# A change to a kernel

A Trainium2 kernel in raw Bass. Each change is traced through the code before it is run; then its result is given, and at the end why.

## The inputs

From the reference program:

~~~python
kernel_name = 'mk_adj_resnorm_d1_adj_128_269211'
_drawn_inputs = setup_inputs
def setup_inputs(seed: int = 0):
    np.random.seed(seed)
    _w = jnp.asarray
    def _rec_inputs():
        import jax
        import jax.numpy as jnp
        _gk = jax.random.key(seed)
        x = -9.806e-05 + 1 * jax.random.normal(jax.random.fold_in(_gk, 1), (8192, 128), jnp.float32)
        _a = jax.random.bernoulli(jax.random.fold_in(_gk, 2), 0.00390625, (8192, 8192))
        _a = jnp.logical_or(_a, jnp.eye(8192, dtype=bool))
        _af = _a.astype(jnp.float32)
        _af = _af * jax.random.uniform(jax.random.fold_in(_gk, 3), (8192, 8192), jnp.float32, 0.05, 1)
        adj = _af
        return x, adj
    x, adj = _rec_inputs()
    def _L0_gnn_setup():
        import jax, jax.numpy as jnp
        import numpy as np
        def _lap_mul(A, x):
            d = 1.0 / jnp.sqrt(jnp.sum(A, axis=-1))
            return d[:, None] * (A @ (d[:, None] * x))
        key = jax.random.key(seed)
        k1, k2, k3, k4, k5, k6 = jax.random.split(key, 6)
        N, D_IN, D_OUT = (4096, 128, 128)
        x = jax.random.normal(k1, (N, D_IN), dtype=jnp.float32)
        A = jax.random.uniform(k2, (N, N), dtype=jnp.float32)
        s1 = 1.0 / np.sqrt(D_IN)
        W1 = jax.random.uniform(k3, (D_IN, D_OUT), minval=-s1, maxval=s1, dtype=jnp.float32)
        b1 = jax.random.uniform(k4, (D_OUT,), minval=-s1, maxval=s1, dtype=jnp.float32)
        W2 = jax.random.uniform(k5, (D_IN, D_OUT), minval=-s1, maxval=s1, dtype=jnp.float32)
        b2 = jax.random.uniform(k6, (D_OUT,), minval=-s1, maxval=s1, dtype=jnp.float32)
        return {'x': x, 'A': A, 'W1': W1, 'b1': b1, 'W2': W2, 'b2': b2, 'sigma': 1, 'k': 4}
    _L0_gnn_all = _L0_gnn_setup()
    _L0_gnn_in = {k: v for k, v in _L0_gnn_all.items() if k in ('W1', 'b1', 'W2', 'b2', )}
    del _L0_gnn_all
    return {
        "x": x,
        "adj": adj,
        "L0_gnn_W1": _L0_gnn_in["W1"],
        "L0_gnn_b1": _L0_gnn_in["b1"],
        "L0_gnn_W2": _L0_gnn_in["W2"],
        "L0_gnn_b2": _L0_gnn_in["b2"],
    }
def setup_inputs(seed=0):
    import zlib
    import numpy as np
    out = dict(_drawn_inputs(seed))
    spreads = {}
    factors = {}
    for name, (base, spread) in spreads.items():
        noise = np.random.default_rng([zlib.crc32(name.encode()), seed]).standard_normal(out[name].shape)
        drawn = base * np.exp(spread * noise) if base else spread * noise
        out[name] = jnp.asarray(drawn.astype(out[name].dtype))
    for name, factor in factors.items():
        out[name] = (out[name] * factor).astype(out[name].dtype)
    return out
~~~

## The kernel

This version passes the check below. Parts that the changes do not touch are left out, as marked.

~~~python
import itertools
import numpy as np
import concourse.bass as bass
from concourse import mybir
from contextlib import ExitStack
F32 = mybir.dt.float32
F32R = mybir.dt.float32r
U32 = mybir.dt.uint32
ALU = mybir.AluOpType
ACT = mybir.ActivationFunctionType
AX = mybir.AxisListType.X
N, D, P = 8192, 128, 128
T = N // P
BC = 512
B = N // BC
TB = BC // P
KNN, TOP = 4, 8
GT = 8
G = T // GT
HB = 9
EC = 2 * BC
NE = N // EC
SQH = B // 2
SLOTS_A, SLOTS_B = 14, 4
# ... lines 25 to 38 stand in the diff
RESTS = 2
LIGHTS, HEAVIES = range(HB), range(HB, B)
LAST = (G - 1) * GT // TB
FIN = (0, 1, 9, 2, 10, 3, 11, 4, 5, 12, 6, 7, 13, 8, 14, 15)
FIN_AT = (24, 30, 36, 42, 49, 56, 62, 69, 75, 82, 89, 96, 103, 110, 116, 129)
OPEN_T, SUM_AFTER, ACC_AT = 6, 4, (9, 20, 40)
SLOT = TB * BC
PT = 2
# ... lines 47 to 53 stand in the diff
C_ID, C_WIN = 0, P
WIN = P + 2 * (SQH - 1)
C_E = C_WIN + WIN
C_MASK = C_E + SQH * P
C_ALL = C_MASK + 2
def constants():
    c = np.zeros((P, C_ALL), np.float32)
    c[:, C_ID:C_ID + P] = np.eye(P)
    c[:, C_WIN + 2 * (SQH - 1):C_WIN + 2 * SQH] = -0.5
    for k in range(SQH):
        c[2 * k:2 * k + 2, C_E + k * P:C_E + (k + 1) * P] = 1.0
    c[0::2, C_MASK] = 1.0
    c[1::2, C_MASK + 1] = 1.0
    return c
def held(b):
    return range(b - DEFER[b], b)
def plan_ab():
    loads, products, closed = [], [], {}
    for b in range(B):
        keep = [q for q in range(b + 1, B) if b in held(q)]
        low = list(range(b))
        high = [q for q in range(b + 1, B) if q not in keep]
        order = []
        while low or high:
            more_high = len(high) * (len(order) + 1) > 0 and len(high) >= len(low)
            order.append((high if more_high else low).pop(0))
        order += keep[::-1] + [b]
        loads.append(order)
    for b in range(B):
        on_arrival = [q for q in loads[b] if q < b]
        ahead = sum(q < b - 1 for q in loads[b][:AHEAD + 1])
        late = [] if b == 0 else [(b - 1, b - 1)] + [(r, b - 1) for r in reversed(held(b - 1))]
        products.append([(b, q) for q in on_arrival[:ahead]] + late + [(b, q) for q in on_arrival[ahead:]])
    products.append([(B - 1, B - 1)] + [(r, B - 1) for r in held(B - 1)])
    two = [(b, q) for b in ORDER_2 for q in range(b + 1, B) if b not in held(q)]
    return loads, products, two
def plan_tail():
    lights = [(b, h) for b in LIGHTS for h in range(LAST, B)]
    quads = [(HB, h) for h in range(OPEN_T)]
    for h in range(OPEN_T, LAST):
        quads += [lights.pop(0), (HB, h)]
    quads += [(HB, h) for h in range(LAST, B)]
    for b in HEAVIES[1:]:
        for h in range(B):
            if h in (B // 3, 2 * B // 3) and lights:
                quads.append(lights.pop(0))
            quads.append((b, h))
    return quads
def build(nc, x, at, W1, b1, W2, b2, consts, out, xs_dram, xh_dram, xl_dram, acc_dram):
    loads, products, two = plan_ab()
    one = [(b, q) for b in range(B) for q in loads[b]]
    n_one = len(one)
    tail = plan_tail()
    load_at = {bq: n for n, bq in enumerate(one)}
    flat = [bq for part_ in products for bq in part_]
    prod_at = {bq: n + 1 for n, bq in enumerate(flat)}
    closed = {b: max(prod_at[bq] for bq in flat if bq[0] == b) for b in range(B)}
    def left(n):
        b, q = one[n]
        if (b, q) not in prod_at:
            return n + 2
        return n + 3 if q < b else B * (q + 1) + AHEAD + 4
    n_slots = SLOTS_A + SLOTS_X + len(SLOTS_Y)
    slot_of, turn_of, before_of, now = [], [], [], [None] * n_slots
    uses = [0] * n_slots
# ... lines 119 to 130 stand in the diff
            k = next_slot(n, [*range(SLOTS_B), *range(SLOTS_A, SLOTS_A + SLOTS_X)])
        slot_of.append(k)
        before_of.append(now[k])
        uses[k] += 1
        turn_of.append(16 * uses[k])
        now[k] = n
    last_in = {}
    for n in range(n_one):
        last_in[slot_of[n]] = n
    ctx = ExitStack()
    with ctx:
        top_of = {"next": -(-nc.sbuf_base // 64) * 64}
        def sb(name, shape, dt=F32, at=None):
            if at is None:
                at = top_of["next"]
                top_of["next"] += -(-int(np.prod(shape[1:])) * 4 // 64) * 64
            top_of[name] = at
            return nc.alloc_sbuf_tensor_at(name, shape, dt, offset=at)
        def sem(name):
            return ctx.enter_context(nc.semaphore(name))
        R1 = sb("R1", [P, 2 * N])
        R2 = sb("R2", [P, N])
        ring = sb("ring", [P, SLOTS_B, TB, BC])
        zh = sb("zh", [P, N], F32R)
        zl = sb("zl", [P, N], F32R)
        sqn = sb("sqn", [P, 2, BC], F32R)
        sel = sb("sel", [P, SQH, P], F32R)
        zst = sb("zst", [P, 2, 2, P], F32R)
        ident = sb("ident", [P, P])
        w1 = sb("w1", [P, D])
        w2 = sb("w2", [P, D])
        b1r = sb("b1r", [P, D])
        b2r = sb("b2r", [P, D])
        masks = sb("masks", [P, 2])
        ones = sb("ones", [P, 1])
        rowsum = sb("rowsum", [P, T])
        dsc = sb("dsc", [P, T])
        sq = sb("sq", [P, T])
        d2s = sb("d2s", [P, T])
        sval_t = sb("sval_t", [P, T * KNN])
        tiny = sb("tiny", [P, 5, GT])
        xs = R1[:, 0:N].rearrange("p (t d) -> p t d", d=D)
        cache = sb("cache", [P, SLOTS_A - SLOTS_2, TB, BC], at=top_of["zh"])
        slots_a = [ring[:, k] for k in range(SLOTS_B)]
        slots_a += [R1[:, N + k * SLOT:N + (k + 1) * SLOT].rearrange("p (k c) -> p k c", c=BC) for k in range(2)]
        slots_a += [cache[:, k] for k in range(SLOTS_A - SLOTS_2)]
        slots_a += [R1[:, k * SLOT:(k + 1) * SLOT].rearrange("p (k c) -> p k c", c=BC) for k in (2, 3)]
        slots_a += [R2[:, b * BC:b * BC + SLOT].rearrange("p (k c) -> p k c", c=BC) for b in SLOTS_Y.values()]
        total = R1[:, N + 2 * SLOT:N + 3 * SLOT]
        tmp = R1[:, 2 * N - SLOT:2 * N]
        half = tmp[:, 0:2 * BC]
        part = tmp[:, 3 * BC:4 * BC]
        e_raw = tmp[:, 0:SQH * P]
        y = tmp[:, 0:BC]
        zn = tmp[:, BC:2 * BC].rearrange("p (j d) -> p j d", j=TB)
        window = tmp[:, 2 * BC:2 * BC + WIN]
        junk = tmp[:, 2 * BC + 256:2 * BC + 256 + P]
        z2 = tmp[:, 3 * BC:4 * BC]
        score = [R1[:, 0:N], R1[:, N:2 * N]]
        raw = [ring[:, :].rearrange("p s k c -> p (s k c)")[:, i * PIECE:(i + 1) * PIECE]
               .rearrange("p (k c) -> p k c", k=PT) for i in range(RAW)]
        over = top_of["ring"] + RAW * PIECE * 4
        ah = sb("ah", [P, SPLIT, PT, BC], F32R, at=over)
# ... lines 194 to 201 stand in the diff
        xg = cut(GT * D).rearrange("p (j d) -> p j d", j=GT)
        flush = cut(BC)
        top = cut(GT * TOP).rearrange("p (j m) -> p j m", j=GT)
        place = cut(GT * TOP).bitcast(U32).rearrange("p (j m) -> p j m", j=GT)
        pairs = cut(GT * 2).rearrange("p (j m) -> p j m", j=GT)
        dist = cut(GT * KNN).rearrange("p (j m) -> p j m", j=GT)
        near = cut(GT * KNN).rearrange("p (j m) -> p j m", j=GT)
        sval = sval_t[:, :].rearrange("p (t m) -> p t m", t=T)
        sidx = cut(T * KNN).bitcast(U32).rearrange("p (t m) -> p t m", t=T)
        assert at_[0] + GT * D <= N
        xgl = sb("xgl", [P, GT, D], F32R, at=top_of["R2"] + 4 * at_[0])
        xsh = sb("xsh", [P, T, D], F32R, at=top_of["zh"])
        xsl = sb("xsl", [P, T, D], F32R, at=top_of["zl"])
        over1 = top_of["R1"] + 4 * N
        ah_2 = [sb(f"ah_2{k}", [P, TB, BC], F32R, at=over1 + k * SLOT * 4) for k in range(2)]
        al_2 = [sb(f"al_2{k}", [P, TB, BC], F32R, at=top_of["R1"] + k * SLOT * 4) for k in range(2)]
        x_last = sb("x_last", [P, 2, 2, TB, D], F32R, at=over1 + 2 * SLOT * 4)
        def half_of_xs(part, q):
            if q >= B - 2:
                return x_last[:, q - (B - 2), part]
            return (xsh, xsl)[part][:, q * TB:(q + 1) * TB]
        spare = R2[:, (B - 1) * BC:B * BC]
        raw_t = [R1[:, k * SLOT:(k + 1) * SLOT].rearrange("p (k c) -> p k c", c=BC) for k in range(3)]
        for name, where in (("raw_sq", top_of["sqn"]), ("raw_z", top_of["zl"] + 3 * SLOT * 4),
                            ("raw_ring", top_of["ring"] + 3 * SLOT * 4)):
            raw_t.append(sb(name, [P, TB, BC], at=where)[:, :, :])
        def low_tile(t):
            return xsl[:, t] if t < (G - 2) * GT else xsh[:, t + GT]
        ah_t = [sb(f"ah_t{k}", [P, TB, BC], F32R, at=top_of["ring"] + k * SLOT * 4) for k in range(2)]
        al_t = [sb("al_t0", [P, TB, BC], F32R, at=top_of["ring"] + 2 * SLOT * 4),
                sb("al_t1", [P, TB, BC], F32R, at=top_of["R1"] + 3 * SLOT * 4)]
        bt = [N]
        def cut1(n):
            bt[0] += n
            return R1[:, bt[0] - n:bt[0]]
        gx = [cut1(TB * KNN * D).rearrange("p (j m d) -> p j m d", j=TB, m=KNN) for _ in range(2)]
        gs = [cut1(BC).rearrange("p (j d) -> p j d", j=TB) for _ in range(2)]
        yf = [cut1(BC) for _ in range(2)]
        xb = [cut1(BC).rearrange("p (j d) -> p j d", j=TB) for _ in range(2)]
        res = [cut1(BC).rearrange("p (j d) -> p j d", j=TB) for _ in range(2)]
        small = sb("small", [P, 2 * TB * (6 + 2 + 1 + 1)])
        ct = [0]
        def cut2(n):
# ... lines 245 to 284 left out
        copied = sem("copied")
# ... lines 286 to 297 left out
        seeded = sem("seeded")
# ... lines 299 to 330 left out
        var_ok = sem("var_ok")
        std_ok = sem("std_ok")
        shift_ok = sem("shift_ok")
        out_ok = sem("out_ok")
        s_out = [sem(f"s_out{k}") for k in range(2)]
        block = ctx.enter_context(nc.Block())
        class Link:
            def __init__(self, eng, own, base):
                self.eng, self.own, self.base, self.n = eng, own, base, 0
            def __call__(self, ins):
                self.n += 1
                ins.then_inc(self.own, 1)
                self.eng.wait_ge(self.own, self.base + self.n)
        def hold(eng):
            eng.sem_inc(gate, 1)
        def bcast(ap, n):
            return ap.unsqueeze(len(ap.shape)).to_broadcast(list(ap.shape) + [n])
        def refine(link, eng, r, y0, a, y1):
            link(eng.tensor_tensor(a, y0, y0, ALU.mult))
            link(eng.tensor_tensor(a, a, r, ALU.mult))
            hold(eng)
            link(eng.tensor_scalar(a, a, -0.5, 1.5, ALU.mult, ALU.add))
            link(eng.tensor_tensor(y1, y0, a, ALU.mult))
        def newton(link, r, root, y0, a, y1):
            link(nc.vector.reciprocal(y0, root))
            refine(link, nc.vector, r, y0, a, y1)
        blocks2 = list(ORDER_2)
        ends = list(itertools.accumulate(sum(r == b for r, q in two) for b in blocks2))
        halves = range(min(q for r, q in two), B)
        last_quad = {}
        filled = [b for b in blocks2 if any(r == b for r, q in two)]
        bank_2 = {b: ROW_BANKS[i % len(ROW_BANKS)] for i, b in enumerate(filled)}
        row_of_bank = {b: filled[i - len(ROW_BANKS)] for i, b in enumerate(filled) if i >= len(ROW_BANKS)}
        made = []
        for e in ends:
            made.append(max(e + 1, made[-1] + STEP_2 if made else 0))
        assert max(prod_at[r, q] for r, q in flat if q < 2 * TB) <= prod_at[B - 1, 2 * TB - 1]
        def free_of_stage_1(eng, k):
            m = last_in[k]
            eng.wait_ge(rows_added, (B - 1) * (m // B) + max(m % B, 1))
            if one[m] in prod_at:
                eng.wait_ge(prod1, prod_at[one[m]])
        for n, (b, q) in enumerate(two):
# ... lines 374 to 380 stand in the diff
        def rounds(k):
            return sum(i in ON_POOL for i in range(k))
        def wait_rounded(eng, g, k):
            if k in ON_POOL:
                eng.wait_ge(rounded_pool, rounds(NP) * g + rounds(k) + 1)
            else:
                eng.wait_ge(rounded, (NP - rounds(NP)) * g + k - rounds(k) + 1)
        def is_first(n):
            return isinstance(n, int) and n == 0
        n_light = [sum(b in LIGHTS for b in FIN[:f + 1]) for f in range(B)]
        n_heavy = [f + 1 - n_light[f] for f in range(B)]
        plain = [h >= LAST for b, h in tail]
        halved = [u for u in range(len(tail)) if not plain[u]]
        place_of = {u: n for n, u in enumerate(halved)}
        def wait_rest(eng, u, part_=RESTS - 1):
            if place_of[u] < BY_POOL:
                eng.wait_ge(al_pool, place_of[u] + 1)
            else:
                eng.wait_ge(al_dve, RESTS * (place_of[u] - BY_POOL) + part_ + 1)
        def wait_halves_free(eng, u):
            if place_of[u] >= 2:
                eng.wait_ge(prod_t, halved[place_of[u] - 2] + 1)
        def wait_yf(eng, f):
            if FIN[f] in LIGHTS:
                eng.wait_ge(yf_light, n_light[f])
            else:
                eng.wait_ge(yf_heavy, n_heavy[f])
        NP, LATE, LATE_IN, GAP = HB * PIECES, 10, 18, 5
        early, late = NP - LATE, LATE
        turn = [[[] for _ in range(NE)] for _ in range(GT)]
        for k in range(late):
            at_k = (2 * k + 1) * LATE_IN // (2 * late)
            turn[at_k // NE][at_k % NE].append((2, early + k))
        for k in range(early):
            at_k = 2 * NE + GAP + ((k + 1) * ((GT - 2) * NE - GAP) - 1) // early
            turn[at_k // NE][at_k % NE].append((1, k))
        turn_last = [[[bk for bk in cell if bk[0] == 2] for cell in row] for row in turn]
        for k in range(NP):
            at_k = 2 * NE + GAP + ((k + 1) * ((GT - 2) * NE - GAP) - 1) // NP
            turn_last[at_k // NE][at_k % NE].append((1, k))
        def is_last(g):
            return isinstance(g, int) and g == G - 1
        def pieces_at(g, j, c):
            table = turn_last if isinstance(g, int) and g == G - 1 else turn
            return [(back, k) for back, k in table[j][c] if not isinstance(g, int) or g >= back]
        def has_next(g, back, k):
            return not (isinstance(g, int) and g == G - 1 and back == 1 and k == NP - 1)
        @block.sync
        def _(sp):
            sp.dma_start(ident[:, :], consts[:, C_ID:C_ID + P]).then_inc(s_const, 16)
            sp.dma_start(e_raw, consts[:, C_E:C_E + SQH * P]).then_inc(s_const, 16)
            sp.dma_start(window, consts[:, C_WIN:C_WIN + WIN]).then_inc(s_const, 16)
            sp.dma_start(masks[:, :], consts[:, C_MASK:C_MASK + 2]).then_inc(s_const, 16)
            sp.dma_start(w1[:, :], W1).then_inc(s_const, 16)
            sp.dma_start(w2[:, :], W2).then_inc(s_const, 16)
            sp.dma_start(b1r[:, :], b1.partition_broadcast(P)).then_inc(s_const, 16)
            sp.dma_start(b2r[:, :], b2.partition_broadcast(P)).then_inc(s_const, 16)
            for n, (b, q) in enumerate(one + two):
# ... lines 439 to 445 stand in the diff
                    sp.wait_ge(rows_added, (B - 1) * (m // B) + max(m % B, 1))
                    if one[m] in prod_at:
# ... lines 448 to 453 stand in the diff
            sp.wait_ge(y_ok, B)
            sp.dma_start(xg, x[:, 0:GT]).then_inc(s_xn, 16)
            def group_loads(g, first):
                for k in range(NP):
                    ib, p = k // PIECES, k % PIECES
                    if not first or k >= RAW:
                        sp.wait_ge(rest, g * NP + (k - RAW + 1))
                    half = p % (TB // PT) * PT
                    src = at[ib, bass.ds(g * (GT // TB) + p // (TB // PT), 1), :, half:half + PT, :]
                    sp.dma_start(raw[k % RAW], src.rearrange("o p k c -> p (o k) c")).then_inc(ld_b[k % RAW], 16)
                    if k == RAW - 1:
                        sp.wait_ge(xg_ok, g + 1)
                        dst = xs_dram[bass.ds(g * GT * P, GT * P)]
                        sp.dma_start(dst.rearrange("(t p) d -> p t d", p=P), xg).then_inc(s_xg, 16)
                        dst = xh_dram[bass.ds(g, 1)].rearrange("o p t d -> p (o t) d")
                        sp.dma_start(dst, xgh[:, :, :].bitcast(F32)).then_inc(s_split, 16)
                        dst = xl_dram[bass.ds(g, 1)].rearrange("o p t d -> p (o t) d")
                        sp.dma_start(dst, xgl[:, :, :].bitcast(F32)).then_inc(s_split, 16)
                        sp.wait_ge(s_xg, 16 * (g + 1))
                        sp.dma_start(xg, x[:, bass.ds((g + 1) * GT, GT)]).then_inc(s_xn, 16)
            group_loads(0, True)
            with sp.Fori(1, G - 1) as g:
                group_loads(g, False)
            def load_t(u):
                b, h = tail[u]
                if u >= RAW_T and plain[u - RAW_T]:
                    sp.wait_ge(prod_t, u - RAW_T + 1)
                elif u >= RAW_T:
                    wait_rest(sp, u - RAW_T)
                sp.dma_start(raw_t[u % RAW_T], at[b, h]).then_inc(ld_t[u % RAW_T], 16)
            def load_xs(g):
                low = g if g < G - 2 else G - 1
                sp.dma_start(xsh[:, g * GT:(g + 1) * GT].bitcast(F32), xh_dram[g]).then_inc(s_xs[g], 16)
                dst = (xsl if g < G - 2 else xsh)[:, low * GT:(low + 1) * GT].bitcast(F32)
                sp.dma_start(dst, xl_dram[g]).then_inc(s_xs[g], 16)
            sp.wait_ge(s_split, 32 * (G - 1))
            sp.wait_ge(placed, T - 1)
            for g in range(2):
                load_t(g)
                sp.wait_ge(gram, NE * (T - 1) + g + 1)
                load_xs(g)
            load_t(2)
            sp.wait_ge(gram, NE * T)
# ... lines 497 to 499 left out
            sp.wait_ge(prodb, NP * (G - 1))
            load_t(5)
            for u in range(RAW_T, len(tail)):
                for g in range(3, G - 1):
                    if u == tail.index((HB, g * GT // TB)) - 1:
                        load_xs(g)
                for k, at_u in enumerate(ACC_AT):
                    if u == at_u:
                        sp.wait_ge(s_acc, 16 * HB * (G - 1))
                        lights = slice(k * HB // len(ACC_AT), (k + 1) * HB // len(ACC_AT))
                        cols = slice(lights.start * BC, lights.stop * BC)
                        sp.dma_start(acc[:, cols].rearrange("p (b c) -> p b c", c=BC),
# ... lines 512 to 514 left out
        def _(pe):
            pe.wait_ge(const_ok, 1)
            started = [0] * B
            def product(b, q):
# ... lines 519 to 521 left out
                pe.wait_ge(ld_a[slot_of[n]], turn_of[n])
# ... lines 523 to 525 left out
                for k in range(TB):
                    i = pe.matmul(PS[:, b % YB], xs[:, q * TB + k], slots_a[slot_of[n]][:, k],
# ... lines 528 to 536 left out
            for b in range(B):
                sums_at = len(products[b]) - (SUMS_EARLY if b == B - 1 else 0)
# ... lines 539 to 561 left out
                i.then_inc(zt, 1)
            def squares(pi):
                b = blocks2[pi]
                k = b % SQH
                pe.wait_ge(z2_ok, pi + 1)
                pe.matmul(PS[:, 6 + b // SQH], window[:, 2 * (SQH - 1 - k):2 * (SQH - 1 - k) + P], z2,
                          start=b in (0, B - 1), stop=b in (SQH - 1, B - 3)).then_inc(sqs, 1)
            pe.wait_ge(y_saved, B - 2)
            pe.wait_ge(sums_read, B)
            ends_of = {b: sum(r == b for r, q in two) for b in filled}
            assert made[B - 2] == len(two) - 1
            for n, (b, q) in enumerate(two):
                first, last = n == last_quad[b] - ends_of[b], n == last_quad[b] - 1
                bank = PS[:, bank_2[b]]
                if first and b == filled[1]:
                    pe.wait_ge(y_saved, b + 1)
                if first and b in row_of_bank:
                    pe.wait_ge(y_ok, blocks2.index(row_of_bank[b]) + 1)
                pe.wait_ge(xl_ok, q - halves[0] + 1)
                pe.wait_ge(rnd_2, n + 1)
                for k in range(TB):
                    pe.matmul(bank, half_of_xs(0, q)[:, k], ah_2[n % 2][:, k], start=first and k == 0, stop=False)
                    pe.matmul(bank, half_of_xs(1, q)[:, k], ah_2[n % 2][:, k], start=False, stop=False)
                pe.wait_ge(al_ok, n + 1)
                for k in range(TB):
                    i = pe.matmul(bank, half_of_xs(0, q)[:, k], al_2[n % 2][:, k],
                                  start=False, stop=last and k == TB - 1)
                i.then_inc(prod2, 1)
                for pi in range(B):
                    if n == made[pi] + 6:
                        squares(pi)
                    if n == made[pi] + 3:
                        z_transposed(pi)
                    if n == made[pi]:
                        z_raw(pi)
            def scores(g, j, c, first):
                par = j % 2
                if c == 0:
                    pe.wait_ge(st_ok, 2 * (GT * g + j) + 2)
                if first and j == 0:
                    pe.wait_ge(z2_ok, min(B, 2 * c + 4))
                    pe.wait_ge(zl_ok, min(B, 2 * c + 4))
                on_seed = is_seeded(first, j, c)
# ... lines 605 to 611 stand in the diff
                    pe.wait_ge(copied, c - 1)
                for h in range(2):
                    cc = 2 * c + h
                    bank = pair(first, j, c)[:, h]
                    cols = slice(cc * BC, (cc + 1) * BC)
                    pe.matmul(bank, zst[:, par, 0], zh[:, cols], start=not on_seed, stop=False, skip_group_check=True)
                    pe.matmul(bank, zst[:, par, 0], zl[:, cols], start=False, stop=False, skip_group_check=True)
                    i = pe.matmul(bank, zst[:, par, 1], zh[:, cols], start=False, stop=on_seed, skip_group_check=True)
                if not on_seed:
                    if first and j == 0 and c % (NE // 2) == 0:
                        pe.wait_ge(sqn_ok, 1 + c // (NE // 2))
                    for h in range(2):
                        cc = 2 * c + h
                        i = pe.matmul(pair(first, j, c)[:, h], sel[:, cc % SQH], sqn[:, cc // SQH], start=False,
                                      stop=True, skip_group_check=True)
                i.then_inc(gram, 1)
            def squares_row(i):
                c = SEEDED[i]
                before = [k for k in range(i) if SEEDED[k] % 3 == c % 3]
                if before:
                    pe.wait_ge(sq_row_ok, before[-1] + 1)
                else:
                    pe.wait_ge(copied, PLAIN_TILES * NE)
                for h in range(2):
                    cc = 2 * c + h
                    m = pe.matmul(pair(False, 0, c)[:, h], sel[:, cc % SQH], sqn[:, cc // SQH], start=True, stop=True)
                m.then_inc(sq_rows, 1)
            def piece(g, k):
                if k:
                    second_half(g, k - 1)
                ib, p, s = k // PIECES, k % PIECES, k % SPLIT
                bank = PS[:, 4 + ib % BANKS]
                if p == 0:
                    if not (isinstance(g, int) and g == 0 and ib < BANKS):
                        pe.wait_ge(flushed, HB * g + max(ib - BANKS + 1, 0))
                    if ib == 0:
                        pe.wait_ge(xg_ok, g + 1)
                wait_rounded(pe, g, k)
                for kk in range(PT):
                    t = p * PT + kk
                    pe.matmul(bank, xgh[:, t], ah[:, s, kk], start=p == 0 and kk == 0, stop=False)
                    i = pe.matmul(bank, xgl[:, t], ah[:, s, kk], start=False, stop=False)
                i.then_inc(ah_read, 1)
# ... lines 655 to 663 left out
            def group_pe(g):
                for j in range(GT):
                    for c in range(NE):
# ... lines 667 to 676 left out
                        if is_first(g) and (j, c) == (PLAIN_TILES - 1, NE - 1):
                            for i in range(len(SEEDED)):
# ... lines 679 to 687 left out
            pe.wait_ge(copied, NE * T)
            pe.wait_ge(flushed, HB * (G - 1))
            def quad(u):
                b, h = tail[u]
                light = b in LIGHTS
                bank = PS[:, 2 + b % 2] if light else PS[:, (b - HB) % 2]
                first, last = h == (LAST if light else 0), h == B - 1
                if first and light and b >= 2:
                    pe.wait_ge(light_ok, b - 1)
                if first and not light and b >= HB + 2:
                    pe.wait_ge(yf_heavy, b - HB - 1)
                if plain[u]:
                    pe.wait_ge(xg_ok, G)
                    pe.wait_ge(ld_t[u % RAW_T], 16 * (u // RAW_T + 1))
                    for k in range(TB):
                        i = pe.matmul(bank, xg[:, (h * TB + k) % GT], raw_t[u % RAW_T][:, k],
                                      start=first and k == 0, stop=last and k == TB - 1)
# ... lines 705 to 718 left out
            def gathered(f):
                light = FIN[f] in LIGHTS
                bank = PS[:, 4 + f % 2] if light else PS[:, (FIN[f] - HB) % 2]
# ... lines 722 to 745 left out
        def _(act):
            saved = 0
            def high_half(q):
                act.wait_ge(xs_ok, q + 1)
                if q < B - 2:
                    free_of_stage_1(act, SLOTS_2 + q // TB)
# ... lines 752 to 754 left out
            def round_2(n):
                act.wait_ge(ld_a[slot_of[n_one + n]], turn_of[n_one + n])
                if n < 2:
                    free_of_stage_1(act, SLOTS_B + n)
                else:
                    act.wait_ge(prod2, n - 1)
                act.activation(ah_2[n % 2][:, :, :], slots_a[slot_of[n_one + n]], ACT.Copy).then_inc(rnd_2, 1)
            for b in range(B):
# ... lines 763 to 772 left out
                while saved < B and all(q <= b for r, q in flat if r == saved):
                    act.wait_ge(prod1, closed[saved])
                    for k, first in SLOTS_Y.items():
                        if first == saved:
                            free_of_stage_1(act, k)
                    act.activation(R2[:, saved * BC:(saved + 1) * BC], PS[:, saved % YB], ACT.Copy)\
# ... lines 779 to 805 left out
            z_split(B - 3)
            z_squares(B - 2)
            def s_of_distances(g):
                act.wait_ge(dist_ok, g + 1)
                act.activation(dist, dist, ACT.Sqrt).then_inc(act3, 1)
                act.wait_ge(act3, g + 1)
                act.activation(near, dist, ACT.Exp, scale=-0.5).then_inc(near_ok, 1)
            def root_of_sums(g):
                act.wait_ge(r2_ok, g + 1)
                act.activation(tiny[:, 1], tiny[:, 0], ACT.Sqrt).then_inc(root2_ok, 1)
            def round_piece(g, k):
                turns = (NP // RAW) * g + k // RAW + 1
                n, k = NP * g + k, k % NP
                act.wait_ge(ld_b[k % RAW], 16 * turns)
                if not (isinstance(g, int) and n < SPLIT):
                    act.wait_ge(ah_read, n - SPLIT + 1)
                    act.wait_ge(rest, n - SPLIT + 1)
                act.activation(ah[:, k % SPLIT], raw[k % RAW], ACT.Copy).then_inc(rounded, 1)
            def flush_unit(g, ib):
                act.wait_ge(prodb, PIECES * (HB * g + ib + 1))
                if not (isinstance(g, int) and g == 0 and ib == 0):
                    act.wait_ge(s_acc, 16 * (HB * g + ib))
                act.activation(flush, PS[:, 4 + ib % BANKS], ACT.Copy).then_inc(flushed, 1)
            def copy_squares(i):
                act.wait_ge(y_ok, B)
                act.wait_ge(sq_rows, i + 1)
                act.activation(sq_row[SEEDED[i]], pair(False, 0, SEEDED[i]), ACT.Copy).then_inc(sq_row_ok, 1)
            def seed(c):
                act.activation(pair(False, 0, c), sq_row[c], ACT.Copy).then_inc(seeded, 1)
            def group_act(g):
                first = isinstance(g, int) and g == 0
                for j in range(GT):
                    for c in range(NE):
                        if c == 0 and not (first and j < 2):
                            act.wait_ge(placed, GT * g + j - 1)
                        if c == 0 and first and j == 0:
                            act.wait_ge(prod2, len(two))
                            act.wait_ge(xl_ok, len(halves))
                        if c == 0 and first and j == 1:
                            act.wait_ge(sqs, B)
                        act.wait_ge(gram, NE * (GT * g + j) + c + 1)
                        act.activation(score[j % 2][:, c * EC:(c + 1) * EC].rearrange("p (b c) -> p b c", b=2),
                                       pair(first, j, c), ACT.Copy).then_inc(copied, 1)
                        if first and (j, c) == (PLAIN_TILES - 1, NE - 1):
                            for i in range(len(SEEDED)):
                                copy_squares(i)
                            act.wait_ge(sq_row_ok, len(SEEDED))
                        if first and (j, c) == (0, 0):
                            z_split(B - 2)
                            z_squares(B - 1)
                        if first and (j, c) == (0, 1):
                            z_split(B - 1)
                        if not first and (j, c) == (1, 3):
                            s_of_distances(g - 1)
                        if not first and (j, c) == (1, 6):
                            root_of_sums(g - 1)
                        for back, k in pieces_at(g, j, c):
                            if has_next(g, back, k) and (k + 1) % NP not in ON_POOL:
                                round_piece(g - back, k + 1)
# ... lines 865 to 870 stand in the diff
                            if k and k % PIECES == 0:
                                flush_unit(g - back, k // PIECES - 1)
            group_act(0)
            round_piece(0, 0)
            for g in (1, 2):
                group_act(g)
            with act.Fori(3, G - 1) as g:
                group_act(g)
            group_act(G - 1)
            flush_unit(G - 2, HB - 1)
            act.wait_ge(prodb, NP * (G - 1))
            def round_t(u):
                act.wait_ge(ld_t[u % RAW_T], 16 * (u // RAW_T + 1))
                wait_halves_free(act, u)
                act.activation(ah_t[place_of[u] % 2][:, :, :], raw_t[u % RAW_T], ACT.Copy).then_inc(rnd_t, 1)
            def load_xb(f):
                if f >= 2:
                    act.wait_ge(out_ok, f - 1)
                act.dma_start(xb[f % 2], x[:, FIN[f] * TB:(FIN[f] + 1) * TB]).then_inc(s_xb[f % 2], 16)
            def weigh(f, j):
                act.wait_ge(s_gx[f % 2][j], 16 * KNN * (f // 2 + 1))
                t = FIN[f] * TB + j
                for m in range(KNN):
                    i = act.activation(gx[f % 2][:, j, m], gx[f % 2][:, j, m], ACT.Copy, scale=sval[:, t, m:m + 1])
                i.then_inc(wt_ok, 1)
            def heavy_y(f):
                act.wait_ge(u_ok, f + 1)
                if f >= 2:
                    act.wait_ge(v_ok, f - 1)
                act.activation(yf[f % 2], PS[:, (FIN[f] - HB) % 2], ACT.Copy).then_inc(yf_heavy, 1)
            def root_var(f):
                act.wait_ge(var_ok, f + 1)
                act.activation(rstd[f % 2], mv[f % 2][:, :, 1], ACT.Sqrt).then_inc(std_ok, 1)
            def normalize(f):
                act.wait_ge(shift_ok, f + 1)
                if f >= 2:
                    act.wait_ge(s_out[f % 2], 16 * (f // 2))
                for j in range(TB):
                    i = act.activation(res[f % 2][:, j], xb[f % 2][:, j], ACT.Identity,
                                       bias=shift[f % 2][:, j:j + 1], scale=rstd[f % 2][:, j:j + 1])
                i.then_inc(out_ok, 1)
            def store(f):
                act.wait_ge(out_ok, f + 1)
# ... lines 914 to 941 left out
        def _(pool):
            def stationary(g, j, first):
                if not (first and j < 2):
                    pool.wait_ge(gram, NE * (GT * g + j - 1))
# ... lines 946 to 949 left out
            def add_unit(g, ib):
                pool.wait_ge(flushed, HB * g + ib + 1)
# ... lines 952 to 1033 left out
            def group_pool(g):
                first = isinstance(g, int) and g == 0
                for j in range(GT):
                    if j < GT - 1:
                        stationary(g, j + 1, first)
                    elif not (isinstance(g, int) and g == G - 1):
                        stationary(g + 1, 0, False)
                    for c in range(NE):
# ... lines 1042 to 1047 left out
                        if (j, c) == (3, 0) and not is_last(g):
# ... lines 1049 to 1055 left out
                        if (j, c) == (2, 3) and not (isinstance(g, int) and g < 2):
                            add_unit(g - 2, HB - 1)
# ... lines 1058 to 1072 left out
            add_unit(G - 2, HB - 1)
# ... lines 1074 to 1093 left out
        def _(v):
# ... lines 1095 to 1100 left out
            def add_quad(b, i):
                n = B * b + i
                if i == 1:
                    v.wait_ge(ld_a[slot_of[n - 1]], turn_of[n - 1])
                else:
                    v.wait_ge(rows_added, (B - 1) * b + i - 1)
                v.wait_ge(ld_a[slot_of[n]], turn_of[n])
                other = slots_a[slot_of[n - 1]] if i == 1 else total.rearrange("p (k c) -> p k c", c=BC)
                v.tensor_tensor(total.rearrange("p (k c) -> p k c", c=BC), other, slots_a[slot_of[n]], ALU.add)\
# ... lines 1110 to 1124 left out
            def low_half(q):
                v.wait_ge(xh_ok, q - halves[0] + 1)
                if q < B - 2:
                    free_of_stage_1(v, SLOTS_2 + B // TB + q // TB)
                v.tensor_tensor(half_of_xs(1, q), xs[:, q * TB:(q + 1) * TB], half_of_xs(0, q).bitcast(F32),
                                ALU.subtract).then_inc(xl_ok, 1)
            for b in range(B):
                for i in range(1, B):
# ... lines 1133 to 1137 left out
                    if b == B - 1:
                        for k, q in enumerate(halves[:-2]):
# ... lines 1140 to 1146 left out
            def make_y(pi):
# ... lines 1148 to 1151 left out
                cols = R2[:, b * BC:(b + 1) * BC]
# ... lines 1153 to 1174 left out
            def rest_2(n):
# ... lines 1176 to 1180 left out
                v.tensor_tensor(al_2[n % 2][:, :, :], slots_a[slot_of[n_one + n]], ah_2[n % 2][:, :, :].bitcast(F32),
                                ALU.subtract).then_inc(al_ok, 1)
            def squares_split(h, step):
                if step == 0:
                    v.wait_ge(sqs, SQH + 2 if h == 0 else B)
                    link(v.tensor_copy(sqn[:, h], PS[:, 6 + h]))
                if step == 1:
                    link(v.tensor_tensor(spare, PS[:, 6 + h], sqn[:, h].bitcast(F32), ALU.subtract))
                if step == 2:
                    link(v.tensor_scalar(spare, spare, masks[:, 1:2], None, ALU.mult))
                if step == 3:
                    link(v.scalar_tensor_tensor(sqn[:, h], sqn[:, h].bitcast(F32), masks[:, 0:1], spare,
                                                ALU.mult, ALU.add))
                    v.sem_inc(sqn_ok, 1)
            squares_at = made[blocks2.index(SQH - 1)] + 8
# ... lines 1196 to 1215 left out
            def find(g, j):
                v.wait_ge(copied, NE * (GT * g + j + 1))
# ... lines 1218 to 1266 left out
            def light_sum(b):
                v.wait_ge(prod_t, tail.index((b, B - 1)) + 1)
                v.wait_ge(s_acc_in[b * len(ACC_AT) // HB], 16)
# ... lines 1270 to 1309 left out
            for u in range(BY_POOL, len(tail)):
# ... lines 1311 to 1317 left out
                for b in LIGHTS:
                    if u == tail.index((b, B - 1)) + SUM_AFTER:
# ... lines 1320 to 1337 left out
def kernel(x, adj, L0_gnn_W1, L0_gnn_b1, L0_gnn_W2, L0_gnn_b2):
# ... lines 1339 to 1341 left out
    at = np.ascontiguousarray(adj.reshape(B, BC, T // TB, TB, P).transpose(0, 2, 4, 3, 1))
    arrays = {
        "x": np.ascontiguousarray(np.asarray(x).reshape(T, P, D).transpose(1, 0, 2)), "at": at,
# ... lines 1345 to 1349 left out
    ins = {k: nc.dram_tensor(k, a.shape, F32, kind="ExternalInput").ap() for k, a in arrays.items()}
# ... lines 1351 to 1353 left out
    acc_dram = nc.dram_tensor("acc_dram", (HB, P, BC), F32, kind="Internal").ap()
# ... lines 1355 to 1357 left out
~~~

## The check

Each version is built for the chip and then run in the instruction-level simulator with its race detector on. The run must end, and the outputs must be finite and agree with the reference within bounds. A version can fail by a data race, a semaphore race, a deadlock, NaN or inf, wrong values, a read of memory that it has not written, or a refusal by the build. The simulator fills memory that was never written with NaN and refuses most reads of bytes that still belong to an earlier tile.

## Change 1, to the kernel above

~~~diff
--- before.py
+++ after.py
@@ -25,14 +25,15 @@
 SLOTS_2, SLOTS_X = 6, 2
 SLOTS_END = (0, 1, 2, 3, SLOTS_2, SLOTS_2 + B // TB)
 SLOTS_Y = {16: 2 * B // 4, 17: 3 * B // 4}
+X_FROM = {14: 2 * B // 4, 15: 3 * B // 4}
 STREAM_END = 12
 ORDER_2 = (0, B - 1, B - 2) + tuple(range(1, B - 2))
 YB = 7
-SUMS_EARLY = 3
+SUMS_EARLY = 2
 STEP_2 = 3
 LOW_AT = 10
 ROW_BANKS = (2, 0, 3)
-DEFER = (0, 1, 2, 3, 4, 4, 3, 2, 2, 1, 0, 0, 0, 0, 0, 0)
+DEFER = (0, 1, 2, 3, 4, 4, 4, 3, 1, 0, 0, 0, 0, 0, 0, 0)
 AHEAD = 3
 RAW_T = 6
 BY_POOL = 2
@@ -47,7 +48,7 @@
 PIECE = PT * BC
 PIECES = GT // PT
 RAW, SPLIT, BANKS = 3, 2, 2
-SEEDED = (3, 4, 5, 6, 7)
+SEEDED = (3, 4, 5, 6, 7, 2)
 PLAIN_TILES = 2
 ON_POOL = tuple(k for k in range(HB * (GT // 2)) if k % 3 == 2 or 31 <= k)
 LN_EPS, D2_EPS, SLOPE = 1e-5, 1e-10, 0.1
@@ -119,12 +120,15 @@
     def next_slot(n, may):
         def free_at(k):
             if now[k] is None:
-                return n_one + SLOTS_B + 1 if SLOTS_A <= k < SLOTS_A + SLOTS_X else -1
+                return -1
+            if n >= n_one and now[k] < n_one and k in X_FROM:
+                return n_one + SLOTS_B + 1
             return left(now[k]) if now[k] < n_one else now[k] + 3
         return min((free_at(k), k) for k in may)[1]
     for n in range(n_one + len(two)):
         if n < n_one - STREAM_END:
-            k = next_slot(n, [*range(SLOTS_A), *(k for k, b in SLOTS_Y.items() if left(n) <= B * (b + 1))])
+            k = next_slot(n, [*range(SLOTS_A), *(k for k, b in SLOTS_Y.items() if left(n) <= B * (b + 1)),
+                              *(k for k, b in X_FROM.items() if left(n) <= B * b)])
         elif n < n_one:
             k = next_slot(n, SLOTS_END)
         else:
@@ -194,8 +198,10 @@
         al = sb("al", [P, SPLIT, PT, BC], F32R, at=over + SPLIT * PIECE * 4)
         xgh = sb("xgh", [P, GT, D], F32R, at=over + 2 * SPLIT * PIECE * 4)
         acc = R2[:, 0:HB * BC]
-        sq_row = {c: R2[:, i * EC:(i + 1) * EC].rearrange("p (b c) -> p b c", b=2) for i, c in enumerate(SEEDED)}
-        at_ = [max(HB * BC, len(SEEDED) * EC)]
+        sq_row = {c: R2[:, i * EC:(i + 1) * EC].rearrange("p (b c) -> p b c", b=2) for i, c in enumerate(SEEDED[:-1])}
+        over_sq = sb("over_sq", [P, 2, 2, BC], at=top_of["sqn"])
+        sq_row[SEEDED[-1]] = over_sq[:, :, 1]
+        at_ = [max(HB * BC, (len(SEEDED) - 1) * EC)]
         def cut(n):
             at_[0] += n
             return R2[:, at_[0] - n:at_[0]]
@@ -374,7 +380,7 @@
             last_quad[b] = n + 1
         CHAIN = 9
         def is_seeded(first, j, c):
-            return c in SEEDED and not (first and j < PLAIN_TILES)
+            return c in SEEDED and not (first and j < PLAIN_TILES + (c == SEEDED[-1]))
         def pair(first, j, c):
             k = c % 2 if first and j == 0 else c % 3
             return PS[:, (0, 2, 6)[k]:(0, 2, 6)[k] + 2]
@@ -439,7 +445,7 @@
                 m = before_of[n]
                 if m is not None and m >= n_one:
                     sp.wait_ge(al_ok, m - n_one + 1)
-                elif m is None and SLOTS_A <= slot_of[n] < SLOTS_A + SLOTS_X:
+                elif n >= n_one and slot_of[n] in X_FROM:
                     sp.wait_ge(prod1, len(flat))
                     sp.wait_ge(xl_ok, len(halves))
                 elif m is not None:
@@ -448,6 +454,9 @@
                         sp.wait_ge(prod1, prod_at[one[m]])
                 sp.dma_start(slots_a[slot_of[n]], at[b, q]).then_inc(ld_a[slot_of[n]], 16)
                 if n < n_one and n % B == B // 2:
+                    for k, b_from in X_FROM.items():
+                        if n // B == b_from:
+                            free_of_stage_1(sp, k)
                     tiles = slice(n // B * TB, (n // B + 1) * TB)
                     sp.dma_start(xs[:, tiles], x[:, tiles]).then_inc(s_x[n // B], 16)
             sp.wait_ge(prod2, len(two))
@@ -605,7 +614,7 @@
                 if first and j == PLAIN_TILES and c == 0:
                     pe.wait_ge(sq_row_ok, len(SEEDED))
                 if on_seed:
-                    pe.wait_ge(seeded, len(SEEDED) * (GT * g + j - PLAIN_TILES) + SEEDED.index(c) + 1)
+                    pe.wait_ge(seeded, len(SEEDED) * (GT * g + j - PLAIN_TILES) + c - SEEDED[-1])
                 elif not (first and j == 0):
                     pe.wait_ge(copied, NE * (GT * g + j) + (c - 2 if c >= 3 else (-1, 0, -2)[c]))
                 elif c >= 2:
@@ -865,6 +874,10 @@
                         if c + 3 in SEEDED and not (first and j < PLAIN_TILES):
                             act.wait_ge(copied, NE * (GT * g + j) + c + 1)
                             seed(c + 3)
+                        last = is_last(g) and j == GT - 1
+                        if c == SEEDED[-1] + 3 and not (first and j < PLAIN_TILES) and not last:
+                            act.wait_ge(copied, NE * (GT * g + j) + c + 1)
+                            seed(SEEDED[-1])
                         if (j, c) == (2, 3) and not (isinstance(g, int) and g < 2):
                             flush_unit(g - 2, HB - 1)
                         for back, k in pieces_at(g, j, c):
~~~

### Trace

1. Hunks in order.
 - Constants: `X_FROM = {14: 8, 15: 12}` is new; `SUMS_EARLY` goes 3 to 2; `DEFER` is reshuffled.
 - `SEEDED` gains a sixth entry, 2, at its end.
 - `next_slot`: slots 14 and 15 become usable in stage 1.
 - `sq_row`: five rows stay in R2; the sixth, `over_sq[:, :, 1]`, is a new tensor at `top_of["sqn"]`.
 - `is_seeded`: c == 2 starts one tile later.
 - Load stream: the condition for slots 14 and 15 in stage 2 changes, and a `free_of_stage_1(sp, k)` is added before an x load.
 - `scores`: the `seeded` wait is renumbered.
 - `group_act`: `seed(SEEDED[-1])` is added after c == 5.

2. Constants and build asserts. The sums of `DEFER` are 0+1+2+3+4+4+3+2+2+1 = 22 before and 0+1+2+3+4+4+4+3+1 = 22 after, so `two` keeps 120 - 22 = 98 entries. With the new `held`, the rows 0..14 have 11, 10, 9, 9, 8, 8, 8, 7, 7, 6, 5, 4, 3, 2, 1 entries. In `ORDER_2` the ends are 11, 11, 12, 22, 31, 40, 48, 56, 64, 71, 78, 84, 89, 93, 96, 98. `made` is then 12, 15, 18, 23, 32, 41, 49, 57, 65, 72, 79, 85, 90, 94, 97, 100. `assert made[B - 2] == len(two) - 1` asks 97 == 97 and holds. The assert on `prod_at[B - 1, 2 * TB - 1]` holds too: `products[15]` runs row 15's q in ascending order, so (15, 7) is the last product with q < 8. `halves` begins at the least q in `two`; q = 5 misses row 0, so it is 5..15.

3. PSUM banks of stage 1. Row b uses bank `b % 7`. Row 1 now ends with (1, 5) in `products[6]`, and row 8 starts in `products[8]`; row 2 ends with (2, 6) in `products[7]`, and row 9 starts in `products[9]`; row 4 ends with (4, 7) in `products[8]`, long before row 11. No row shares a bank with a live one. The code that acts on `SUMS_EARLY` inside the PE loop is left out; with 16 products in `products[15]` its place moves from 13 to 14, which only delays it.

4. Slots 14 and 15. By the `slots_a` list, 0..3 are the ring, 4 and 5 are R1's upper half, 6..13 are the cache, and 14 and 15 are R1 columns 4096..6143 and 6144..8191. As x blocks of 512 columns these are blocks 8..11 and 12..15, matching `X_FROM`. Could a tile still sit there when x arrives? It is admitted only if `left(n) <= B * b`: at most 128 or 192, against x loads at n = 136 and 200. Before those loads sp runs `free_of_stage_1(sp, k)`, which waits for `rows_added` and, if multiplied, `prod1` of the slot's last tenant. Slot 14's latest possible held tenant has 16(q+1)+7 <= 128, so q <= 6 and its product needs loads only up to about 119; no cycle. Later x blocks come behind the same sp wait.

5. Does `last_in[14]` exist? Loads 0..13 take slots 0..13 at free_at -1. Load 14 is (0, 1), with left 16*2+7 = 39, so it goes to 14; load 15 is (0, 0), left 23, and goes to 15. Both keys exist. Peak occupancy is row 4: 4+1 tiles for q = 4, 4 for q = 5, 3 for q = 6, 1 for q = 7, thus 13 of 18 slots, leaving five for tiles that last two or three loads. Stage 2's first use waits for all of `prod1` and `xl_ok`, which covers readers of xs, and `turn_of` continues from the earlier uses. This closes.

6. The seed counters. In a full tile act seeds c = 3..7 at c = 0..4, then 2 at c = 5, six in all. For j = 2 the waits are c - 2 = 1..5 for c = 3..7; for j = 3, c = 2 asks 6*1+0 = 6, which is that last seed. The counts agree. `seed(2)` writes `pair(False, 0, 2)`, banks 6 and 7, after `copied` for c = 5 of the same banks; no later unit of the tile uses them (c = 2 and 5 only). The matmul without `start` then adds because those bits were set by earlier matmuls, as the Trainium skill's PSUM page states for a seed written by ScalarE. The last tile skips its extra seed.

7. Where the sixth row lives. `sqn` is [P, 2, 512], 1024 words or 4096 bytes, a multiple of 64, so `sel` follows at once with 8*128 = 1024 words. `over_sq` is [P, 2, 2, 512], 2048 words over both. `[:, :, 1]` takes words 512..1023, which are `sqn[:, 1]`, and words 1536..2047, which are `sel[:, 4]` to `sel[:, 7]`. Question: does anything read those after `copy_squares(5)`?

8. Ordering around the copy. `squares_row(0..5)` reads sel and sqn; `copy_squares(5)` waits `sq_rows >= 6`, so all those reads are finished. For c = 2 the squares use banks 6 and 7 after `sq_row_ok >= 3`, the copy of c = 5. PE then enters j = 2 through `pe.wait_ge(sq_row_ok, len(SEEDED))`, all six. So no race: later reads see the overwritten words for certain.

9. Later reads. Units c = 0 and 1 are never seeded; they read `sel[:, 0..3]` and `sqn[:, 0]`, which survive. Units 3..7 are seeded from j = 2. Unit 2 at first, j = 2: `is_seeded` gives c in SEEDED and not (2 < 2 + 1), which is False. It takes the plain branch, with cc = 4 and 5: `pe.matmul(..., sel[:, cc % SQH], sqn[:, cc // SQH], ...)`, so the stationary operands are `sel[:, 4]` and `sel[:, 5]`. Those are words 1536..1791 of the shared area, just overwritten by `copy_squares(5)`. From j = 3 unit 2 is seeded, so exactly one tile is hit.

10. Effect. `sel[:, 4]` should pick rows 8 and 9 of `sqn[:, 0]`, giving minus half the squared norm of block 4. It now holds, on every partition, the first 128 words of the second half of the sixth row: negative values for block 5's nodes. The matmul sums over all partitions, so it multiplies a negative number by the sum of the negative squares of eight blocks. The result is positive where a negative term belongs. All columns 2048..3071 of tile 2 gain score, and rows 256..383 choose neighbours there with wrong scores. The values stay finite in the score; whether the distance is clamped before `Sqrt` is in lines left out. The operand dtype is unchanged, F32R `sel`; the Trainium skill does not say how a builder would view plain F32 bytes there.

11. Weighing. The slots, asserts, banks and counters close. The certain fault on every schedule is unit 2 of tile 2 reading `sel[:, 4]` and `sel[:, 5]` after the sixth square row is copied over them. Nothing printed refills them. It is ordered, initialised and in bounds, so the forecast is wrong values in the rows of that tile, with NaN from a negative squared distance as a lesser possibility.

Verdict before the run: it gives wrong values (chance of passing: 5 in 100).

### Result

The version read memory that it had not written, or went out of bounds.

~~~text
RuntimeError: Attempt to read data for sbuf tensor sel_55 (id: 12) accessed memory that's potentially conflicting with
  - over_sq_74 (line 152, 
~~~

## Trying a fix

Step 9 found it: the refused read of `sel_55` is tile 2, unit 2 using `sel[:, 4]`, which `over_sq_74` now owns; line 152 belongs to `over_sq_74`, and the message is cut there. Seeding that unit too, with its count shifted by one, removes the read and keeps the sixth row.

~~~diff
--- before.py
+++ after.py
@@ -381,5 +381,5 @@
         CHAIN = 9
         def is_seeded(first, j, c):
-            return c in SEEDED and not (first and j < PLAIN_TILES + (c == SEEDED[-1]))
+            return c in SEEDED and not (first and j < PLAIN_TILES)
         def pair(first, j, c):
             k = c % 2 if first and j == 0 else c % 3
@@ -615,5 +615,5 @@
                     pe.wait_ge(sq_row_ok, len(SEEDED))
                 if on_seed:
-                    pe.wait_ge(seeded, len(SEEDED) * (GT * g + j - PLAIN_TILES) + c - SEEDED[-1])
+                    pe.wait_ge(seeded, len(SEEDED) * (GT * g + j - PLAIN_TILES) + c - SEEDED[-1] + 1)
                 elif not (first and j == 0):
                     pe.wait_ge(copied, NE * (GT * g + j) + (c - 2 if c >= 3 else (-1, 0, -2)[c]))
@@ -860,4 +860,5 @@
                                 copy_squares(i)
                             act.wait_ge(sq_row_ok, len(SEEDED))
+                            seed(SEEDED[-1])
                         if first and (j, c) == (0, 0):
                             z_split(B - 2)
~~~

The first seed of unit 2 follows all six row copies, when its banks are free. Seeds then run 2, 3 to 7, 2 again, so tile 2 waits for 1 to 6 and tile 3 starts at 7. Later plain units read only `sel[:, 0]` to `sel[:, 3]` and `sqn[:, 0]`. The risks are an overlap test coarser than bytes, and a fault in left-out slot or bank code that this one hid. Chance of passing: 82 in 100.

The patched version passed the check.

The pass confirms that seeding unit 2 of tile 2 removes the refused read, and that the shifted counts and later plain reads pass; the patched version was not run on a chip. The patch cures the fault: that unit now takes its norms from the sixth row instead of overwritten words of `sel`. It keeps the sixth row and gives up the later start of c == 2 in `is_seeded`, at the price of one extra `seed`. No run tested a hunk alone.

## Why change 1 failed

Before the change no square row was copied over `sel`, so its plain reads were safe.

A chip's result would be wrong (not run): by the code, those matmuls would add products of square-row data instead of the selected norms.

The trace in hindsight. Step 9 had the deciding read. Step 11 went wrong in naming how it shows: "It is ordered, initialised and in bounds, so the forecast is wrong values". That assumed the simulator judges only whether bytes were written and ordered. The check printed above also refuses "most reads of bytes that still belong to an earlier tile", and step 7 had already established two named tensors over the same bytes, so a refused read was likely before any value could be compared.

Step 10's arithmetic on spoiled scores describes what would come after the refusal and is not run. The possible NaN from a negative squared distance in step 11 is not a second fault. It hangs on the same read, which the patched version does not make.

The `seeded` counts of step 6 hold for the version they describe; the patched version adds one seed ahead of them.

To carry over. When a change lays a new named tensor over a live one, list every later read under the old name that touches bytes last written under the new one, including the first tile that still takes the old branch. In this simulator most such reads are refused for ownership before their wrong values reach a comparison.
